# A change to a kernel

A Trainium2 kernel in raw Bass. Each change is traced through the code before it is run; then its result is given, and at the end why.

## The inputs

From the reference program:

~~~python
kernel_name = 'mk_xattn_ffn_d1_seqx_r2_d386d2'
~~~

The reference program's inputs, by name, type and shape:

~~~text
x: float32 [1, 4096, 512]
ctx_2048: float32 [1, 3202, 1024]
mask_BxS2_if0: int32 [1, 3202]
L0_xattn_W_in: float32 [512, 512]
L0_xattn_b_in: float32 [512]
L0_xattn_g_res: float32 [512]
L0_xattn_g_init: float32 [1024]
L0_ffn_w1: float32 [512, 2048]
L0_ffn_b1: float32 [2048]
L0_ffn_w2: float32 [2048, 512]
L0_ffn_b2: float32 [512]
~~~

## The kernel

This version passes the check below. Parts that the changes do not touch are left out, as marked.

~~~python
import math
from contextlib import ExitStack
import concourse.bass as bass
from concourse import mybir
ALU = mybir.AluOpType
ACT = mybir.ActivationFunctionType
F32 = mybir.dt.float32
F32R = mybir.dt.float32r
BF16 = mybir.dt.bfloat16
I32 = mybir.dt.int32
U32 = mybir.dt.uint32
P = 128
S, D, HID = 4096, 512, 2048
CTX, DG = 3202, 1024
TI = 4
GR = P * TI
NG = S // GR
NT = S // P
K = D // P
M = HID // P
XR = 16
SR = 4
R = 4
# ... lines 24 to 27 left out
NA = 2
STEP = BLK - HIST
# ... lines 30 to 33 left out
MJ = 26
WCH = 8
WC = 2048
HB = 4
# ... lines 38 to 40 left out
A = -math.expm1(-0.001)
# ... lines 42 to 44 left out
def wait_apart(engine, sem, value):
    engine.wait_ge(sem, value)
    engine.nop(nofuse=True)
class Tally:
    def __init__(self, sem):
        self.sem, self.n, self.base = sem, 0, 0
    def inc(self, ins):
        ins.then_inc(self.sem, 1)
        self.n += 1
        return self.base + self.n
    def looped(self, i, first, per):
        self.entered, self.per = self.n, per
        self.base = (i - first) * per
# ... lines 58 to 61 left out
def xattn_ffn(nc, x, ctx, mask, w_in, b_in, g_res, g_init, w1, b1, w2, b2, out):
# ... lines 63 to 69 left out
    x1_dram = nc.dram_tensor("x1_part", [NG, P, TI, D], F32, kind="Internal").ap()
    table = nc.dram_tensor("scan_table", [NB * STEP, D], F32, kind="Internal").ap()
    es = ExitStack()
    with es:
        def sb(name, shape, dt=F32):
            return es.enter_context(nc.sbuf_tensor(name, shape, dt))
        def sem(name):
            return es.enter_context(nc.semaphore(name))
        HEAD = 2 * WCH * WC * 4
        KB = 1024
# ... lines 80 to 82 left out
        def place(name, shape, dt=F32, size=0, offset=None):
            where = at[0] if offset is None else offset
            t = nc.alloc_sbuf_tensor_at(name, shape, dt, offset=where)
            if offset is None:
                at[0] += size
            return t
        w_hi_at = at[0]
# ... lines 90 to 101 left out
        x_next = place("x_next", [P, TI, D], F32, 8 * KB)
        n_rows_at = at[0]
        n_rows = place("n_rows", [P, TI, D], F32, 8 * KB)
        g_f32 = place("g_f32", [P, D], F32, 2 * KB)
        h_hi = place("h_hi", [P, HB, GR], F32R, 8 * KB)
        h_lo = place("h_lo", [P, HB, GR], F32R, 8 * KB)
# ... lines 108 to 115 stand in the diff
        win_raw = place("win_raw", [P, K, D], F32, offset=w_hi_at + 4 * WC * 4)
        early_at = [x_next_at]
        def early(name, shape, dt=F32):
            t = place(name, shape, dt, offset=early_at[0])
            n = 2 if dt == BF16 else 4
            for v in shape[1:]:
                n *= v
            early_at[0] += -(-n // 32) * 32
            assert early_at[0] <= x_next_at + 8 * KB
            return t
# ... lines 126 to 131 stand in the diff
        b2_b = sb("b2_b", [P, D])
        g_init_b = sb("g_init_b", [P, D])
# ... lines 134 to 143 stand in the diff
        st_a = sb("st_a", [P, 2, 6])
        mv_a = sb("mv_a", [P, XR, 2])
        va_a = sb("va_a", [P, 2])
# ... lines 147 to 149 left out
        st_b = sb("st_b", [P, TI, 6])
        mv_b = sb("mv_b", [P, TI, 2])
        va_b = sb("va_b", [P, TI])
        rb = sb("rb", [P, TI])
        ss_h = sb("ss_h", [P, R])
        ss_l = sb("ss_l", [P, R])
        ss = sb("ss", [P, R])
        rc = sb("rc", [P, R])
        mask_i = early("mask_i", [P, MJ], I32)
        part_i = early("part_i", [P, 3, MJ], I32)
        part_f = early("part_f", [P, 3, MJ])
        cum_f = early("cum_f", [P, 3, MJ])
        one_row = early("one_row", [P, MJ])
        cum_i = early("cum_i", [P, 3, MJ], I32)
        ia = early("ia", [P, MJ], I32)
        ib = early("ib", [P, MJ], I32)
# ... lines 166 to 173 stand in the diff
        plug_f = early("plug_f", [P, NG, TI])
        plug = sb("plug", [P, NT], I32)
        idx = sb("idx", [P, TI], I32)
        def bank(name):
            return es.enter_context(nc.psum_tensor(name, [P, 512], F32))
# ... lines 179 to 185 stand in the diff
        small_loaded = sem("small_loaded")
        xa_loaded = [sem(f"xa_loaded{i}") for i in range(XR)]
        x1_stored = [sem(f"x1_stored{i}") for i in range(SR)]
        w1_loaded = [sem(f"w1_loaded{i}") for i in range(4)]
        w2_loaded = [sem(f"w2_loaded{i}") for i in range(4)]
# ... lines 191 to 196 stand in the diff
        gathered = [sem(f"gathered{i}") for i in range(TI)]
        out_stored = sem("out_stored")
        consts_made = sem("consts_made")
        mask_cleared = sem("mask_cleared")
        tot_ready = sem("tot_ready")
        tot_summed = sem("tot_summed")
        onehots = sem("onehots")
        counted = sem("counted")
# ... lines 205 to 211 stand in the diff
        mv_a_ready = sem("mv_a_ready")
        ra_ready = sem("ra_ready")
# ... lines 214 to 217 left out
        t_hi = sem("t_hi")
        t_lo = sem("t_lo")
        acc_done = sem("acc_done")
        h_used = sem("h_used")
        acc_read = sem("acc_read")
# ... lines 223 to 227 left out
        sq_done = sem("sq_done")
        rc_ready = sem("rc_ready")
        scaled = sem("scaled")
        l3_ready = sem("l3_ready")
        carried = sem("carried")
# ... lines 233 to 240 left out
        act_self = sem("act_self")
        dve_self = sem("dve_self")
        pool_self = sem("pool_self")
# ... lines 244 to 247 left out
        def _(sp):
# ... lines 249 to 257 left out
            def load_tile(t):
                sp.dma_start(xa(t), x_v[t // TI, :, t % TI, :]).then_inc(xa_loaded[t % XR], 16)
# ... lines 260 to 266 left out
            def block_rows(b):
                return ctx_v[bass.ds(block_start(b), BLK), :].rearrange("(p j) d -> p j d", j=R)
            def load_low_half(b):
                sp.dma_start(cl[:], block_rows(b)[:, :, 0:D]).then_inc(cl_loaded, 16)
            def load_high_half(b, j):
                wait_apart(sp, sq_done, R * b + j - 1)
                sp.dma_start(ch[:, j % 2, :], block_rows(b)[:, j, D:DG]).then_inc(ch_loaded[j % 2], 16)
            def store_block(b, src):
                wait_apart(sp, block_ready, b + 1)
                sp.dma_start(table[bass.ds(STEP * b, STEP), :].rearrange("(p j) d -> p j d", j=R),
                             src[HP:P, :, :]).then_inc(table_stored, 16)
            def load_w1(q):
                c = slice(q * D, (q + 1) * D)
                sp.dma_start(w_raw[:, 0:K, c], w1_v[:, :, c]).then_inc(w1_loaded[q], 16)
# ... lines 281 to 283 left out
            def store_x1(t):
                wait_apart(sp, acc_read, t + 1)
                sp.dma_start(x1_dram[t // TI, :, t % TI, :], xa(t)).then_inc(x1_stored[t % SR], 16)
# ... lines 287 to 330 stand in the diff
            load_w2(3)
# ... lines 332 to 344 stand in the diff
                    load_high_half(NA + g + 1, 0)
                    load_high_half(NA + g + 1, 1)
                    load_low_half(NA + g + 1)
                for i in range(TI):
                    wait_apart(sp, acc_read, NT + TI * g + i + 1)
                    sp.dma_start(out_v[g, :, i, :], x_cur[:, i, :]).then_inc(out_stored, 16)
# ... lines 351 to 359 left out
        def _(pool):
            own = Tally(pool_self)
            def step(ins):
                wait_apart(pool, pool_self, own.inc(ins))
# ... lines 364 to 380 left out
            def scales(t0, n):
                u = slice(t0 % XR, t0 % XR + n)
                wait_apart(pool, mv_a_ready, t0 + n)
                step(pool.tensor_scalar(va_a[:, 0:n], mv_a[:, u, 1], 1.0 + RMS_EPS, LN_EPS * RMS_EPS, ALU.mult, ALU.add))
                step(pool.tensor_tensor(ra[:, u], va_a[:, 0:n], neg_half[:, 0:n], ALU.pow))
                step(pool.tensor_tensor(mr_a[:, 0:n], mv_a[:, u, 0], ra[:, u], ALU.mult))
                pool.tensor_scalar(na_bias[:, u], mr_a[:, 0:n], -1.0, 1.0, ALU.mult, ALU.mult).then_inc(ra_ready, n)
            def low_w1(q, k, high_ready):
                pool.wait_ge(w_hi_done, high_ready)
                r = slice(q * D, (q + 1) * D)
                pool.tensor_tensor(w_lo[:, k, r], w_raw[:, k, r], w_hi[:, k, r].bitcast(F32),
                                   ALU.subtract).then_inc(w1_ready, 1)
            def low_w2(c, q, high_ready):
                pool.wait_ge(w_hi_done, high_ready)
                r = slice(q * D, (q + 1) * D)
                pool.tensor_tensor(w_lo[:, 4 + c, r], w_raw[:, 4 + c, r], w_hi[:, 4 + c, r].bitcast(F32),
                                   ALU.subtract).then_inc(w2_ready, 1)
            def context_scale(b):
                pool.wait_ge(sq_done, R * b + R)
                step(pool.tensor_tensor(ss[:], ss_h[:], ss_l[:], ALU.add))
                step(pool.tensor_scalar(ss[:], ss[:], 1.0 / DG, RMS_EPS, ALU.mult, ALU.add))
                step(pool.tensor_tensor(rc[:], ss[:], neg_half[:], ALU.pow))
                pool.tensor_scalar(rc[:], rc[:], B_COEF, 1.0, ALU.mult, ALU.mult).then_inc(rc_ready, 1)
            def times_g_init(b, j, rows):
                pool.wait_ge(sq_done, R * b + j + 1)
                pool.tensor_tensor(rows[:, j, :], rows[:, j, :], g_init_b[:], ALU.mult).then_inc(g_scaled, 1)
            def gather_indices(g):
                step(pool.tensor_copy(idx[:], plug[:, bass.ds(TI * g, TI)]))
            def add_bias(i):
                step(pool.tensor_tensor(x_next[:, i, :], x_next[:, i, :], b_in_b[:], ALU.add))
            def add_context(g, i, blocks):
                rows = table[0:STEP * blocks, :]
                pool.indirect_dma_start(x_next[:, i, :], None, rows, bass.IndirectOffsetOnAxis(
                    ap=idx[:, i:i + 1].bitcast(U32), axis=0), compute_op=ALU.add).then_inc(gathered[i], 16)
            def group_scale(g):
# ... lines 416 to 424 stand in the diff
                band_part(q)
            pool.sem_inc(consts_made, 1)
            scales(4, 2)
# ... lines 428 to 465 stand in the diff
                for i in range(TI):
# ... lines 467 to 479 stand in the diff
                if prep:
                    gather_indices(g + 1)
                    pool.wait_ge(x_next_loaded, 16 * (g + 2))
# ... lines 483 to 501 left out
        def _(act):
            own = Tally(act_self)
# ... lines 504 to 516 left out
            def high_w2(c):
                act.wait_ge(w2_loaded[c], 16)
                act.activation(w_hi[:, 4 + c, :], w_raw[:, 4 + c, :], ACT.Copy).then_inc(w_hi_done, 1)
# ... lines 520 to 528 left out
                               scale=ra[:, u:u + 1]).then_inc(n_ready, 1)
            def tile_high(t):
# ... lines 531 to 537 stand in the diff
                act.activation(high, rows[:, j, :], ACT.Square, accum_out=ss_l[:, j:j + 1]).then_inc(sq_done, 1)
            def scale_rows(b, rows, js):
                if 0 in js:
                    act.wait_ge(rc_ready, b + 1)
                for j in js:
                    act.wait_ge(g_scaled, R * b + j + 1)
                    act.activation(rows[:, j, :], rows[:, j, :], ACT.Copy, scale=rc[:, j:j + 1]).then_inc(scaled, 1)
            def transposed_high(g, i):
                act.wait_ge(t_done, NT + TI * g + i + 1)
                act.activation(xt_hi[:, :, i * P:(i + 1) * P], t_bank[i % 2][:].rearrange("p (k r) -> p k r", k=K),
                               ACT.Copy).then_inc(t_hi, 1)
            tile_norm(0)
            act.wait_ge(g_res_loaded, 16)
# ... lines 551 to 595 stand in the diff
                    transposed_high(0, 0)
# ... lines 597 to 601 left out
            def group(g, scan, prep):
                first = isinstance(g, int) and g == 0
                for m in range(M):
# ... lines 605 to 608 left out
                    act.wait_ge(h_used, NT + M * g + m - HB + 1)
# ... lines 610 to 626 stand in the diff
                            for j in range(SR):
                                act.wait_ge(x1_stored[j], 16 * NT // SR)
# ... lines 629 to 645 left out
        def _(pe):
            pe.wait_ge(consts_made, 4)
            for k in range(K):
                pe.wait_ge(win_loaded[k // 2], 16)
                for c in range(K):
                    ins = nc.tensor.transpose(acc[k][:, c * P:(c + 1) * P], win_raw[:, c, k * P:(k + 1) * P], ident[:])
# ... lines 652 to 663 stand in the diff
                nc.tensor.matmul(dst, a_hi, b_hi, start=first, stop=False)
                nc.tensor.matmul(dst, a_hi, b_lo, start=False, stop=False)
# ... lines 666 to 687 stand in the diff
                    ins = nc.tensor.matmul(h_bank[0][:, 0:NT], oh_p[:, j, :], oh_q[:, j, :], start=(j == 0), stop=(j == MJ - 1))
# ... lines 689 to 696 stand in the diff
                for k in range(K):
                    ins = nc.tensor.transpose(t_bank[i % 2][:, k * P:(k + 1) * P], n_rows[:, i, k * P:(k + 1) * P], ident[:])
# ... lines 699 to 718 stand in the diff
                if t == 31:
# ... lines 720 to 725 stand in the diff
                if m % 4 == 0:
# ... lines 727 to 730 left out
                if m == 0:
                    pe.wait_ge(t_hi, NT + TI * (g + 1))
                    pe.wait_ge(t_lo, NT + TI * (g + 1))
                for k in range(K):
                    c = slice(m * P, (m + 1) * P)
                    ins = split_product(h_bank[m % 2][:], w_hi[:, k, c], w_lo[:, k, c], xt_hi[:, k, :], xt_lo[:, k, :],
                                        k == 0, k == K - 1)
                ins.then_inc(ffn1_done, 1)
            def ffn2(g, m):
# ... lines 740 to 747 left out
                for i in range(TI):
                    s = slice(i * P, (i + 1) * P)
                    ins = split_product(acc[i][:], h_hi[:, m % HB, s], h_lo[:, m % HB, s], w_hi[:, c, r], w_lo[:, c, r],
                                        m == 0, m == M - 1)
                    if m == M - 1 and i < TI - 1:
                        ins.then_inc(acc_done, 1)
                ins.then_inc(h_used, 1)
            def group(g, scan, prep):
                for m in range(M):
                    if m == M - 1 and prep:
                        transpose_second(g + 1, 0)
                        transpose_second(g + 1, 1)
# ... lines 760 to 767 stand in the diff
                for m in range(M - LAG, M):
# ... lines 769 to 775 left out
        def _(dve):
            own = Tally(dve_self)
            def step(ins):
                dve.wait_ge(dve_self, own.inc(ins))
# ... lines 780 to 782 left out
            def tile_stats(t):
                dve.wait_ge(xa_loaded[t % XR], 16 * (t // XR) + 16)
                wait_apart(dve, dve_self, own.inc(dve.bn_stats(st_a[:, t % 2, :], xa(t))))
# ... lines 786 to 803 stand in the diff
                for j in js:
                    ins = dve.scalar_tensor_tensor(rows[:, j, :], carry, A ** (j + 1), rows[:, j, :], ALU.mult, ALU.add)
                if R - 1 in js:
                    ins.then_inc(block_ready, 1)
# ... lines 808 to 812 left out
            def mask_parts():
# ... lines 814 to 818 left out
                for v in range(3):
                    step(dve.tensor_tensor_scan(cum_f[:, v, :], one_row[:], part_f[:, v, :], 0.0, ALU.mult, ALU.add))
# ... lines 821 to 828 stand in the diff
                step(dve.tensor_tensor(ic[:], cum_f[:, 2, :], ia[:], ALU.add))
# ... lines 830 to 834 left out
            def mask_places():
                step(dve.tensor_copy(fa[:], ia[:]))
                step(dve.tensor_scalar(fa[:], fa[:], -1.0, None, ALU.add))
# ... lines 838 to 843 stand in the diff
                bits(ic[:], ia[:], TI - 1, ALU.bitwise_and)
                step(dve.tensor_tensor(ib[:], ib[:], ic[:], ALU.bitwise_or))
                step(dve.tensor_copy(pos_q[:], ib[:]))
# ... lines 847 to 866 stand in the diff
                for i in range(1, TI):
                    step(dve.tensor_tensor(cnt[:, :, i], cnt[:, :, i], cnt[:, :, i - 1], ALU.add))
# ... lines 869 to 878 stand in the diff
            def second_stats(g, i):
                dve.wait_ge(gathered[i], 16 * (g + 1))
                wait_apart(dve, dve_self, own.inc(dve.bn_stats(st_b[:, i, :], x_next[:, i, :])))
                dve.bn_aggr(mv_b[:, i, :], st_b[:, i, :]).then_inc(mv_b_ready, 1)
            def second_norm(g, i):
                dve.wait_ge(mv_b_ready, TI * (g + 1))
                dve.wait_ge(rb_ready, g + 1)
                if isinstance(g, int) and g == 0:
                    dve.wait_ge(t_done, NT - TI + i + 1)
                else:
                    dve.wait_ge(t_done, NT + TI * g)
                dve.tensor_scalar(n_rows[:, i, :], x_next[:, i, :], mv_b[:, i, 0:1], rb[:, i:i + 1],
                                  ALU.subtract, ALU.mult).then_inc(n_b_ready, 1)
            def transposed_low(g, i):
                dve.wait_ge(t_hi, NT + TI * g + i + 1)
                dve.tensor_tensor(xt_lo[:, :, i * P:(i + 1) * P], t_bank[i % 2][:].rearrange("p (k r) -> p k r", k=K),
# ... lines 895 to 902 stand in the diff
            tile_stats(4)
            tile_stats(5)
            for t in range(NT):
                if t > 0:
# ... lines 907 to 963 stand in the diff
                for m in range(M):
# ... lines 965 to 967 left out
                    dve.wait_ge(gelu_done, CREDIT + M * g + m + 1)
# ... lines 969 to 979 stand in the diff
                        for k in range(K):
                            r = slice(3 * D, 4 * D)
                            dve.tensor_tensor(w_lo[:, k, r], w_raw[:, k, r], w_hi[:, k, r].bitcast(F32),
                                              ALU.subtract).then_inc(w1_late, 1)
# ... lines 984 to 999 left out
                for i in range(TI):
                    if i < TI - 1:
                        dve.wait_ge(acc_done, (TI - 1) * g + i + 1)
                    else:
                        dve.wait_ge(h_used, NT + M * (g + 1))
# ... lines 1005 to 1011 stand in the diff
                own.looped(g, NB - NA, TI)
# ... lines 1013 to 1035 left out
~~~

## The check

Each version is built for the chip and then run in the instruction-level simulator with its race detector on. The run must end, and the outputs must be finite and agree with the reference within bounds. A version can fail by a data race, a semaphore race, a deadlock, NaN or inf, wrong values, a read of memory that it has not written, or a refusal by the build. The simulator fills memory that was never written with NaN and refuses most reads of bytes that still belong to an earlier tile. The race detector takes semaphore waits and drains, with what follows from them, as order. Queue order serves between TensorE's matmuls and transposes, except in the row-tile case below; on another engine it does not order a compute instruction's write after an earlier compute instruction's read, whatever the distance. It also counts as data races, when nothing orders them, two engines on one PSUM bank and 32-partition quadrant, reads included; two matmuls from different row tiles of one tiling mode into one bank and quadrant; and two Pool instructions in which different Q7 cores both read or both write the same 16 partitions, the cores being counted from each operand's start partition. A wait on an engine's compute instruction covers its earlier compute instructions. Most reads of SBUF or PSUM bytes last written under another tensor's name are refused, padding included.

## Change 1, to the kernel above

~~~diff
--- before.py
+++ after.py
@@ -108,8 +108,6 @@
         cl = place("cl", [P, R, D], F32, 8 * KB)
         ch_at = at[0]
         ch = place("ch", [P, 2, D], F32, 4 * KB)
-        l3_hi = place("l3_hi", [P, D], F32R, offset=ch_at)
-        l3_lo = place("l3_lo", [P, D], F32R, offset=ch_at + 2 * KB)
         xa_even = place("xa_even", [P, XR // 2, D], F32, offset=xt_at)
         xa_odd = place("xa_odd", [P, XR // 2, D], F32, offset=w_hi_at + 6 * WC * 4)
         oh_p = place("oh_p", [P, MJ, P], BF16, offset=w_hi_at + 5 * WC * 4)
@@ -126,6 +124,7 @@
         oh_q = early("oh_q", [P, MJ, NT], BF16)
         ch_all = place("ch_all", [P, R, D], F32, offset=x_cur_at)
         cl_next = place("cl_next", [P, R, D], F32, offset=w_lo_at + 5 * WC * 4)
+        ch_next = place("ch_next", [P, R, D], F32, offset=w_hi_at)
         def xa(t):
             return (xa_odd if t // 8 % 2 else xa_even)[:, t % 8, :]
         b_in_b = sb("b_in_b", [P, D])
@@ -134,10 +133,9 @@
         ident = sb("ident", [P, P])
         tri = early("tri", [P, P])
         ones = early("ones", [P, P])
-        band = early("band", [P, P])
-        band_hi = sb("band_hi", [P, P], F32R)
-        band_lo = sb("band_lo", [P, P], F32R)
+        band = sb("band", [P, P])
         iota_p = early("iota_p", [P, P])
+        iota_b = early("iota_b", [P, P], BF16)
         b1_c = sb("b1_c", [P, M])
         g_res_c = sb("g_res_c", [P, K])
         neg_half = sb("neg_half", [P, TI])
@@ -166,8 +164,8 @@
         ic = early("ic", [P, MJ], I32)
         fa = early("fa", [P, MJ])
         fb = early("fb", [P, MJ])
-        pos_p = early("pos_p", [P, MJ])
-        pos_q = early("pos_q", [P, MJ])
+        pos_p = early("pos_p", [P, MJ], BF16)
+        pos_q = early("pos_q", [P, MJ], BF16)
         cnt = early("cnt", [P, NG, TI])
         row_tot = early("row_tot", [P, NG])
         grp = early("grp", [P, NG])
@@ -179,7 +177,8 @@
         t_bank = [bank(f"t_bank{i}") for i in range(2)]
         h_bank = [bank(f"h_bank{i}") for i in range(2)]
         acc = [bank(f"acc{i}") for i in range(TI)]
-        first_bank = [t_bank[0], t_bank[1], acc[2], acc[3]]
+        first_bank = [t_bank[0], t_bank[1], acc[2]]
+        p_bank = [acc[0], acc[1], h_bank[1]]
         mask_loaded = sem("mask_loaded")
         win_loaded = [sem(f"win_loaded{i}") for i in range(2)]
         g_res_loaded = sem("g_res_loaded")
@@ -191,6 +190,7 @@
         cl_loaded = sem("cl_loaded")
         cl_next_loaded = sem("cl_next_loaded")
         ch_all_loaded = sem("ch_all_loaded")
+        ch_next_loaded = sem("ch_next_loaded")
         ch_loaded = [sem(f"ch_loaded{i}") for i in range(2)]
         table_stored = sem("table_stored")
         x_next_loaded = sem("x_next_loaded")
@@ -205,7 +205,6 @@
         cnt_ready = sem("cnt_ready")
         cnt_summed = sem("cnt_summed")
         plug_ready = sem("plug_ready")
-        band_ready = sem("band_ready")
         win_t = sem("win_t")
         win_hi_done = sem("win_hi_done")
         win_lo_done = sem("win_lo_done")
@@ -287,44 +286,43 @@
             def wait_x1(t):
                 wait_apart(sp, x1_stored[t % SR], 16 * (t // SR + 1))
             sp.sem_inc(table_stored, STORED)
-            for t in range(1, 6):
+            for t in range(1, 8):
                 load_tile(t)
             wait_apart(sp, zeroed, 2)
             load_first_rows(ch_all, slice(D, DG), ch_all_loaded)
+            load_tile(8)
             load_first_rows(cl, slice(0, D), cl_loaded)
-            for t in range(6, XR):
-                load_tile(t)
+            load_tile(9)
+            sp.dma_start(ch_next[:], block_rows(1)[:, :, D:DG]).then_inc(ch_next_loaded, 16)
+            sp.dma_start(cl_next[:], block_rows(1)[:, :, 0:D]).then_inc(cl_next_loaded, 16)
             for t in range(NT):
                 if t > 0:
                     store_x1(t - 1)
-                if t >= 3:
-                    wait_x1(t - 3)
-                    if t - 3 + XR < NT:
-                        load_tile(t - 3 + XR)
-                if t == 4:
-                    sp.dma_start(cl_next[:], block_rows(1)[:, :, 0:D]).then_inc(cl_next_loaded, 16)
-                if t == 8:
-                    wait_apart(sp, sq_done, R)
-                    sp.dma_start(ch_all[:], block_rows(1)[:, :, D:DG]).then_inc(ch_all_loaded, 16)
-                if t == 15:
+                if t + 10 < NT:
+                    if t + 10 >= XR:
+                        wait_x1(t + 10 - XR)
+                    load_tile(t + 10)
+                if t == 16:
                     store_block(0, cl)
-                if t == 17:
+                if t == 18:
+                    wait_apart(sp, plug_ready, 1)
+                    for j in range(TI):
+                        wait_x1(j)
+                    sp.dma_start(x_next[:], x1_dram[0, :, :, :]).then_inc(x_next_loaded, 16)
+                if t == 20:
                     wait_apart(sp, table_stored, STORED + 16)
                     load_low_half(NA)
-                if t == 19:
-                    wait_apart(sp, plug_ready, 1)
-                    wait_apart(sp, band_ready, 1)
-                    sp.dma_start(x_next[:], x1_dram[0, :, :, :]).then_inc(x_next_loaded, 16)
+                if t == 21:
+                    store_block(1, cl_next)
                 if t == 22:
-                    store_block(1, cl_next)
                     load_high_half(NA, 0)
                     load_high_half(NA, 1)
-                if t == 25:
+                if t == 26:
                     wait_apart(sp, table_stored, STORED + 16 * 2)
                     load_w2(1)
-                if t == 27:
+                if t == 28:
                     load_w1(2)
-                if t == 29:
+                if t == 30:
                     load_w1(3)
             store_x1(NT - 1)
             load_w2(2)
@@ -332,13 +330,14 @@
             for t in range(NT - SR, NT):
                 wait_x1(t)
             def group(g, scan, more, prep):
+                if scan:
+                    b = NA + g
+                    load_high_half(b, 2)
+                    load_high_half(b, 3)
                 if prep:
                     wait_apart(sp, x_cur_ready, g + 1)
                     sp.dma_start(x_next[:], x1_dram[g + 1, :, :, :]).then_inc(x_next_loaded, 16)
                 if scan:
-                    b = NA + g
-                    load_high_half(b, 2)
-                    load_high_half(b, 3)
                     store_block(b, cl)
                 if more:
                     wait_apart(sp, table_stored, STORED + 16 * (NA + g + 1))
@@ -416,9 +415,9 @@
                 wait_apart(pool, mv_b_ready, TI * (g + 1))
                 step(pool.tensor_scalar(va_b[:], mv_b[:, :, 1], LN_EPS, 1.0, ALU.add, ALU.mult))
                 pool.tensor_tensor(rb[:], va_b[:], neg_half[:], ALU.pow).then_inc(rb_ready, 1)
-            scales(0, 1)
             pool.memset(cl[:], 0.0).then_inc(zeroed, 1)
             pool.memset(ch_all[:], 0.0).then_inc(zeroed, 1)
+            scales(0, 1)
             scales(1, 1)
             scales(2, 2)
             for q in range(HP):
@@ -428,38 +427,44 @@
             for t in range(NT):
                 if t % 2 == 0 and t + 6 < NT:
                     scales(t + 6, 2)
-                if t == 3:
+                if t == 5:
                     pool.wait_ge(small_loaded, 16 * 4)
-                if 3 <= t <= 6:
-                    times_g_init(0, t - 3, cl)
-                if t == 6:
+                if 5 <= t <= 8:
+                    times_g_init(0, t - 5, cl)
+                if t == 8:
                     context_scale(0)
-                if t in (8, 9):
+                if 9 <= t <= 12:
+                    times_g_init(1, t - 9, cl_next)
+                if t == 12:
+                    context_scale(1)
+                if t in (13, 14):
                     for k in (0, 1):
-                        low_w1(0, 2 * (t - 8) + k, 1)
-                if 10 <= t <= 13:
-                    times_g_init(1, t - 10, cl_next)
-                if t == 13:
-                    context_scale(1)
-                if t in (15, 16):
+                        low_w1(0, 2 * (t - 13) + k, 1)
+                if t in (16, 17):
                     for q in (0, 1):
-                        low_w2(0, 2 * (t - 15) + q, 2)
-                if t in (19, 20):
-                    for k in (0, 1):
-                        low_w1(1, 2 * (t - 19) + k, 3)
-                if t == 20:
+                        low_w2(0, 2 * (t - 16) + q, 2)
+                if t == 19:
                     pool.wait_ge(plug_ready, 1)
                     gather_indices(0)
                     pool.wait_ge(x_next_loaded, 16)
-                if t in (21, 22):
-                    add_bias(2 * (t - 21))
-                    add_bias(2 * (t - 21) + 1)
+                if t in (20, 21):
+                    add_bias(2 * (t - 20))
+                    add_bias(2 * (t - 20) + 1)
                 if t == 23:
                     wait_apart(pool, table_stored, STORED + 16 * 2)
                     for i in range(TI):
                         add_context(0, i, 2)
+                if t in (26, 27):
+                    for k in (0, 1):
+                        low_w1(1, 2 * (t - 26) + k, 3)
             group_scale(0)
+            for q in range(4):
+                low_w2(1, q, 4)
             def group(g, scan, prep):
+                if scan:
+                    for j in range(R):
+                        times_g_init(NA + g, j, cl)
+                    context_scale(NA + g)
                 pool.wait_ge(n_b_ready, TI * (g + 1))
                 if not isinstance(g, int) or g > 0:
                     pool.wait_ge(out_stored, 16 * TI * g)
@@ -467,13 +472,6 @@
                     ins = pool.tensor_tensor(x_cur[:, i, :], x_next[:, i, :], b2_b[:], ALU.add)
                 ins.then_inc(x_cur_ready, 1)
                 first = isinstance(g, int) and g == 0
-                if first:
-                    for q in range(4):
-                        low_w2(1, q, 4)
-                if scan:
-                    for j in range(R):
-                        times_g_init(NA + g, j, cl)
-                    context_scale(NA + g)
                 if first:
                     for k in range(K):
                         low_w1(2, k, 5)
@@ -531,7 +529,7 @@
                 act.wait_ge(t_done, t + 1)
                 if t >= HB:
                     act.wait_ge(h_used, t - HB + 1)
-                act.activation(h_hi[:, t % HB, :], first_bank[t % 4][:], ACT.Copy).then_inc(t_hi, 1)
+                act.activation(h_hi[:, t % HB, :], first_bank[t % 3][:], ACT.Copy).then_inc(t_hi, 1)
             def squares(b, j, high, rows):
                 v = own.inc(act.activation(high, high, ACT.Square, accum_out=ss_h[:, j:j + 1]))
                 act.wait_ge(act_self, v)
@@ -551,45 +549,47 @@
             for k in range(K):
                 act.wait_ge(win_t, k + 1)
                 act.activation(win_hi[:, k, :], acc[k][:], ACT.Copy, scale=g_res_c[:, k:k + 1]).then_inc(win_hi_done, 1)
+            tile_high(0)
             tile_norm(1)
-            tile_high(0)
             for v, src in ((g_init_b, g_init[0:D]), (b_in_b, b_in), (b2_b, b2)):
                 act.dma_start(v[:], src.rearrange("(a n) -> a n", a=1).to_broadcast([P, D])).then_inc(small_loaded, 16)
             act.dma_start(b1_c[:], b1.rearrange("(m p) -> p m", p=P),
                           allow_slow_non_contiguous=True).then_inc(small_loaded, 16)
+            tile_high(1)
             tile_norm(2)
-            tile_high(1)
             for t in range(NT):
                 if t + 2 < NT:
                     tile_high(t + 2)
                 if t + 3 < NT:
                     tile_norm(t + 3)
-                if t == 1:
+                if t == 8:
                     load_w1(0)
-                if t == 6:
+                if t == 11:
                     load_w2(0)
-                if t == 11:
+                if t == 15:
                     load_w1(1)
-                if 3 <= t <= 6:
-                    if t == 3:
+                if 5 <= t <= 8:
+                    if t == 5:
                         act.wait_ge(ch_all_loaded, 32)
                         act.wait_ge(cl_loaded, 32)
-                    squares(0, t - 3, ch_all[:, t - 3, :], cl)
-                if t == 7:
+                    squares(0, t - 5, ch_all[:, t - 5, :], cl)
+                if 9 <= t <= 12:
+                    if t == 9:
+                        act.wait_ge(ch_next_loaded, 16)
+                        act.wait_ge(cl_next_loaded, 16)
+                    squares(1, t - 9, ch_next[:, t - 9, :], cl_next)
+                if t in (10, 11):
+                    scale_rows(0, cl, (2 * (t - 10), 2 * (t - 10) + 1))
+                if t == 13:
                     high_w1(0)
-                if t in (8, 9):
-                    scale_rows(0, cl, (2 * (t - 8), 2 * (t - 8) + 1))
-                if 10 <= t <= 13:
-                    if t == 10:
-                        act.wait_ge(ch_all_loaded, 48)
-                        act.wait_ge(cl_next_loaded, 16)
-                    squares(1, t - 10, ch_all[:, t - 10, :], cl_next)
-                if t == 14:
+                if t in (14, 15):
+                    scale_rows(1, cl_next, (2 * (t - 14), 2 * (t - 14) + 1))
+                if t == 16:
                     high_w2(0)
-                if t in (15, 16):
-                    scale_rows(1, cl_next, (2 * (t - 15), 2 * (t - 15) + 1))
-                if t == 18:
+                if t == 20:
                     high_w1(1)
+                if t == 29:
+                    high_w2(1)
                 if t == 30:
                     for j in range(SR):
                         act.wait_ge(x1_stored[j], 16 * 24 // SR)
@@ -610,17 +610,16 @@
                     act.activation(h_hi[:, m % HB, :], h_bank[m % 2][:], ACT.Gelu, bias=b1_c[:, m:m + 1])
                     act.wait_ge(h_split, ONE + M * g + m)
                     act.activation(g_f32[:], h_bank[m % 2][:], ACT.Gelu, bias=b1_c[:, m:m + 1]).then_inc(gelu_done, 1)
-                    if scan and 1 <= m < 1 + R:
-                        j, b = m - 1, NA + g
-                        act.wait_ge(ch_loaded[j % 2], 16 * (2 * g + j // 2 + 1))
-                        if j == 0:
-                            act.wait_ge(cl_loaded, 16 * (b + 1))
-                        squares(b, j, ch[:, j % 2, :], cl)
-                    if scan and m == 6:
+                    if scan and m <= 2:
+                        b = NA + g
+                        for j in ((0, 1), (2,), (3,))[m]:
+                            act.wait_ge(ch_loaded[j % 2], 16 * (2 * g + j // 2 + 1))
+                            if j == 0:
+                                act.wait_ge(cl_loaded, 16 * (b + 1))
+                            squares(b, j, ch[:, j % 2, :], cl)
+                    if scan and m == 4:
                         scale_rows(NA + g, cl, range(R))
                     if first:
-                        if m == 0:
-                            high_w2(1)
                         if m == 5:
                             high_w1(2)
                         if m == 7:
@@ -652,12 +651,12 @@
                 ins.then_inc(win_t, 1)
             def transpose_first(t):
                 pe.wait_ge(n_ready, t + 1)
-                if t >= 4:
-                    pe.wait_ge(t_lo, t - 3)
-                elif t >= 2:
+                if t >= 3:
+                    pe.wait_ge(t_lo, t - 2)
+                elif t == 2:
                     pe.wait_ge(win_lo_done, K)
                 for k in range(K):
-                    ins = nc.tensor.transpose(first_bank[t % 4][:, k * P:(k + 1) * P],
+                    ins = nc.tensor.transpose(first_bank[t % 3][:, k * P:(k + 1) * P],
                                               n_rows[:, t % TI, k * P:(k + 1) * P], ident[:])
                 ins.then_inc(t_done, 1)
             def split_product(dst, a_hi, a_lo, b_hi, b_lo, first, final):
@@ -666,22 +665,22 @@
                 return nc.tensor.matmul(dst, a_lo, b_hi, start=False, stop=final)
             def project(t):
                 pe.wait_ge(t_lo, t + 1)
-                if t >= 2:
-                    pe.wait_ge(acc_read, t - 1)
+                if t >= 3:
+                    pe.wait_ge(acc_read, t - 2)
                 for k in range(K):
                     c = slice(k * P, (k + 1) * P)
                     if t == 0:
                         pe.wait_ge(win_hi_done, k + 1)
                         pe.wait_ge(win_lo_done, k + 1)
-                    ins = split_product(acc[t % 2][:], h_hi[:, t % HB, c], h_lo[:, t % HB, c],
+                    ins = split_product(p_bank[t % 3][:], h_hi[:, t % HB, c], h_lo[:, t % HB, c],
                                         win_hi[:, k, :], win_lo[:, k, :], k == 0, k == K - 1)
                 ins.then_inc(h_used, 1)
-            def carry(b, dst):
+            def carry(b, rows, dst):
                 pe.wait_ge(l3_ready, b + 1)
-                split_product(dst, band_hi[:], band_lo[:], l3_hi[:], l3_lo[:], True, True).then_inc(carried, 1)
+                nc.tensor.matmul(dst, band[:], rows[:, R - 1, :], start=True, stop=True).then_inc(carried, 1)
             def mask_totals():
                 pe.wait_ge(tot_ready, 1)
-                nc.tensor.matmul(h_bank[1][:, 0:3], tri[:], part_f[:, :, 0], start=True, stop=True).then_inc(tot_summed, 1)
+                nc.tensor.matmul(h_bank[0][:, 64:67], tri[:], part_f[:, :, 0], start=True, stop=True).then_inc(tot_summed, 1)
             def count_positions():
                 pe.wait_ge(onehots, 3)
                 for j in range(MJ):
@@ -689,8 +688,8 @@
                 ins.then_inc(counted, 1)
             def count_before():
                 pe.wait_ge(cnt_ready, 1)
-                nc.tensor.matmul(h_bank[1][:, 0:NG], tri[:], row_tot[:], start=True, stop=True)
-                nc.tensor.matmul(h_bank[1][:, 64:64 + NG], ones[:], row_tot[:], start=True, stop=True).then_inc(cnt_summed, 1)
+                nc.tensor.matmul(h_bank[0][:, 64:64 + NG], tri[:], row_tot[:], start=True, stop=True)
+                nc.tensor.matmul(h_bank[0][:, 96:96 + NG], ones[:], row_tot[:], start=True, stop=True).then_inc(cnt_summed, 1)
             def transpose_second(g, i):
                 pe.wait_ge(n_b_ready, TI * g + i + 1)
                 pe.wait_ge(t_lo, NT + TI * g + i - 1)
@@ -699,20 +698,22 @@
                 ins.then_inc(t_done, 1)
             transpose_first(0)
             transpose_first(1)
-            for t in range(NT):
+            project(0)
+            transpose_first(2)
+            for t in range(1, NT):
                 if t + 2 < NT:
                     transpose_first(t + 2)
-                if t == 1:
+                if t == 3:
                     mask_totals()
-                if t == 8:
+                if t == 12:
                     count_positions()
-                if t == 10:
+                if t == 14:
+                    pe.wait_ge(consts_made, 5)
+                    carry(0, cl, acc[3][:])
+                if t == 15:
                     count_before()
-                if t == 12:
-                    pe.wait_ge(band_ready, 1)
-                    carry(0, h_bank[0][:])
-                if t == 19:
-                    carry(1, h_bank[0][:])
+                if t == 18:
+                    carry(1, cl_next, acc[3][:])
                 if t == 30:
                     transpose_second(0, 0)
                     transpose_second(0, 1)
@@ -720,6 +721,7 @@
                     transpose_second(0, 2)
                     transpose_second(0, 3)
                 project(t)
+            pe.wait_ge(acc_read, NT - 2)
             pe.wait_ge(block_ready, NA)
             def ffn1(g, m):
                 pe.wait_ge(gelu_done, M * g + m + 1)
@@ -760,8 +762,8 @@
                     ffn1(g, m)
                     if m >= LAG:
                         ffn2(g, m - LAG)
-                    if scan and m == 8:
-                        carry(NA + g, t_bank[0][:])
+                    if scan and m == 6:
+                        carry(NA + g, cl, t_bank[0][:])
                 if prep:
                     transpose_second(g + 1, 2)
                     transpose_second(g + 1, 3)
@@ -786,18 +788,19 @@
                 dve.bn_aggr(mv_a[:, t % XR, :], st_a[:, t % 2, :]).then_inc(mv_a_ready, 1)
             def tile_low(t):
                 dve.wait_ge(t_hi, t + 1)
-                dve.tensor_tensor(h_lo[:, t % HB, :], first_bank[t % 4][:], h_hi[:, t % HB, :].bitcast(F32),
+                dve.tensor_tensor(h_lo[:, t % HB, :], first_bank[t % 3][:], h_hi[:, t % HB, :].bitcast(F32),
                                   ALU.subtract).then_inc(t_lo, 1)
             def tile_add(t):
                 dve.wait_ge(h_used, t + 1)
-                dve.tensor_tensor(xa(t), acc[t % 2][:], xa(t), ALU.add).then_inc(acc_read, 1)
+                dve.tensor_tensor(xa(t), p_bank[t % 3][:], xa(t), ALU.add).then_inc(acc_read, 1)
             def scan_row(b, rows, j):
                 if j == 1:
                     dve.wait_ge(scaled, R * b + R)
-                step(dve.scalar_tensor_tensor(rows[:, j, :], rows[:, j - 1, :], A, rows[:, j, :], ALU.mult, ALU.add))
-            def split_last(rows):
-                step(dve.tensor_copy(l3_hi[:], rows[:, R - 1, :]))
-                dve.tensor_tensor(l3_lo[:], rows[:, R - 1, :], l3_hi[:].bitcast(F32), ALU.subtract).then_inc(l3_ready, 1)
+                ins = dve.scalar_tensor_tensor(rows[:, j, :], rows[:, j - 1, :], A, rows[:, j, :], ALU.mult, ALU.add)
+                if j == R - 1:
+                    ins.then_inc(l3_ready, 1)
+                else:
+                    step(ins)
             def add_carry(b, carry, rows, js):
                 if 0 in js:
                     dve.wait_ge(carried, b + 1)
@@ -821,8 +824,9 @@
                 dve.tensor_copy(part_f[:, :, 0], cum_f[:, :, MJ - 1]).then_inc(tot_ready, 1)
             def mask_positions():
                 dve.wait_ge(tot_summed, 1)
-                step(dve.tensor_tensor(cum_f[:], cum_f[:], h_bank[1][:, 0:3].unsqueeze(2).to_broadcast([P, 3, MJ]), ALU.add))
+                step(dve.tensor_tensor(cum_f[:], cum_f[:], h_bank[0][:, 64:67].unsqueeze(2).to_broadcast([P, 3, MJ]), ALU.add))
                 step(dve.tensor_copy(cum_i[:], cum_f[:]))
+            def mask_carries():
                 bits(ia[:], cum_i[:, 0, :], 11, ALU.logical_shift_right)
                 step(dve.tensor_tensor(ib[:], cum_f[:, 1, :], ia[:], ALU.add))
                 bits(ia[:], ib[:], 11, ALU.logical_shift_right)
@@ -838,6 +842,8 @@
                 step(dve.tensor_scalar(fb[:], fa[:], 0.0, float(S), ALU.is_lt, ALU.mult))
                 step(dve.tensor_tensor(fa[:], fa[:], fb[:], ALU.add))
                 step(dve.tensor_scalar(ia[:], fa[:], -1.0, float(S), ALU.max, ALU.min))
+            def mask_rows():
+                step(dve.tensor_copy(iota_b[:], iota_p[:]))
                 bits(ib[:], ia[:], 2, ALU.arith_shift_right, P - 1, ALU.bitwise_and)
                 step(dve.tensor_copy(pos_p[:], ib[:]))
                 bits(ib[:], ia[:], 9, ALU.arith_shift_right, 2, ALU.logical_shift_left)
@@ -847,20 +853,16 @@
             def one_hots_p(j0, j1):
                 n = j1 - j0
                 dve.tensor_tensor(oh_p[:, j0:j1, :], pos_p[:, j0:j1].unsqueeze(2).to_broadcast([P, n, P]),
-                                  iota_p[:].unsqueeze(1).to_broadcast([P, n, P]), ALU.is_equal).then_inc(onehots, 1)
+                                  iota_b[:].unsqueeze(1).to_broadcast([P, n, P]), ALU.is_equal).then_inc(onehots, 1)
             def one_hots_q():
                 dve.tensor_tensor(oh_q[:], pos_q[:].unsqueeze(2).to_broadcast([P, MJ, NT]),
-                                  iota_p[:, 0:NT].unsqueeze(1).to_broadcast([P, MJ, NT]), ALU.is_equal).then_inc(onehots, 1)
-            def low_w_in():
+                                  iota_b[:, 0:NT].unsqueeze(1).to_broadcast([P, MJ, NT]), ALU.is_equal).then_inc(onehots, 1)
+            def low_w_in(ks):
                 dve.wait_ge(g_res_loaded, 16)
-                for k in range(K):
+                for k in ks:
                     dve.wait_ge(win_hi_done, k + 1)
                     dve.scalar_tensor_tensor(win_lo[:, k, :], acc[k][:], g_res_c[:, k:k + 1], win_hi[:, k, :].bitcast(F32),
                                              ALU.mult, ALU.subtract).then_inc(win_lo_done, 1)
-            def split_band():
-                dve.wait_ge(consts_made, 5)
-                step(dve.tensor_copy(band_hi[:], band[:]))
-                dve.tensor_tensor(band_lo[:], band[:], band_hi[:].bitcast(F32), ALU.subtract).then_inc(band_ready, 1)
             def count_rows():
                 dve.wait_ge(counted, 1)
                 step(dve.tensor_scalar(cnt[:].rearrange("p g i -> p (g i)"), h_bank[0][:, 0:NT], 1.0, None, ALU.min))
@@ -869,10 +871,10 @@
                 dve.tensor_copy(row_tot[:], cnt[:, :, TI - 1]).then_inc(cnt_ready, 1)
             def finish_plug():
                 dve.wait_ge(cnt_summed, 1)
-                step(dve.tensor_copy(grp[:], h_bank[1][:, 64:64 + NG]))
+                step(dve.tensor_copy(grp[:], h_bank[0][:, 96:96 + NG]))
                 step(dve.tensor_tensor_scan(fa[:, 0:NG], one_row[:, 0:NG], grp[:], -1.0, ALU.mult, ALU.add))
                 step(dve.tensor_tensor(fa[:, 0:NG], fa[:, 0:NG], grp[:], ALU.subtract))
-                step(dve.tensor_tensor(fa[:, 0:NG], fa[:, 0:NG], h_bank[1][:, 0:NG], ALU.add))
+                step(dve.tensor_tensor(fa[:, 0:NG], fa[:, 0:NG], h_bank[0][:, 64:64 + NG], ALU.add))
                 step(dve.tensor_tensor(plug_f[:], cnt[:], fa[:, 0:NG].unsqueeze(2).to_broadcast([P, NG, TI]), ALU.add))
                 dve.tensor_scalar(plug[:], plug_f[:].rearrange("p g i -> p (g i)"), 0.0, float(OFF), ALU.max, ALU.add).then_inc(plug_ready, 1)
             LOW = 2047
@@ -895,8 +897,9 @@
                                   xt_hi[:, :, i * P:(i + 1) * P].bitcast(F32), ALU.subtract).then_inc(t_lo, 1)
             tile_stats(0)
             tile_stats(1)
-            low_w_in()
+            low_w_in((0, 1))
             tile_low(0)
+            low_w_in((2, 3))
             tile_stats(2)
             tile_stats(3)
             tile_low(1)
@@ -907,57 +910,54 @@
                     tile_add(t - 1)
                 if t + 2 < NT:
                     tile_low(t + 2)
-                if t == 0:
+                if t == 1:
                     mask_parts()
+                if t == 4:
+                    mask_positions()
+                if t == 5:
+                    mask_carries()
+                if t == 6:
+                    mask_places()
+                if t == 7:
+                    mask_rows()
+                if t == 8:
+                    one_hots_q()
+                if t == 9:
+                    one_hots_p(0, MJ // 2)
+                if t == 10:
+                    one_hots_p(MJ // 2, MJ)
+                if t == 12:
+                    scan_row(0, cl, 1)
+                    scan_row(0, cl, 2)
+                if t == 13:
+                    scan_row(0, cl, 3)
+                    count_rows()
+                if t == 15:
+                    add_carry(0, acc[3][:], cl, range(R))
+                if t == 16:
+                    scan_row(1, cl_next, 1)
+                    scan_row(1, cl_next, 2)
+                    finish_plug()
+                if t == 17:
+                    scan_row(1, cl_next, 3)
+                if t == 19:
+                    add_carry(1, acc[3][:], cl_next, (0, 1))
+                if t == 20:
+                    add_carry(1, acc[3][:], cl_next, (2, 3))
                 if t + 6 < NT:
                     tile_stats(t + 6)
-                if t == 2:
-                    mask_positions()
-                if t == 3:
-                    mask_places()
-                    one_hots_q()
-                if t == 4:
-                    one_hots_p(0, MJ // 2)
-                if t == 5:
-                    one_hots_p(MJ // 2, MJ)
-                if t == 6:
-                    split_band()
-                if t == 9:
-                    count_rows()
-                if t == 11:
-                    scan_row(0, cl, 1)
-                    scan_row(0, cl, 2)
-                    scan_row(0, cl, 3)
-                    split_last(cl)
-                if t == 12:
-                    finish_plug()
-                if t == 13:
-                    add_carry(0, h_bank[0][:], cl, (0, 1))
-                if t == 14:
-                    add_carry(0, h_bank[0][:], cl, (2, 3))
-                if t == 17:
-                    scan_row(1, cl_next, 1)
-                    scan_row(1, cl_next, 2)
-                if t == 18:
-                    scan_row(1, cl_next, 3)
-                    split_last(cl_next)
-                if t == 20:
-                    add_carry(1, h_bank[0][:], cl_next, (0, 1))
-                if t == 21:
-                    add_carry(1, h_bank[0][:], cl_next, (2, 3))
-                if t in (26, 27):
-                    second_stats(0, 2 * (t - 26))
-                    second_stats(0, 2 * (t - 26) + 1)
                 if t == 28:
-                    second_norm(0, 0)
-                    second_norm(0, 1)
+                    for i in range(TI):
+                        second_stats(0, i)
                 if t == 29:
-                    second_norm(0, 2)
+                    for i in range(TI):
+                        second_norm(0, i)
                 if t == 30:
-                    second_norm(0, 3)
+                    transposed_low(0, 0)
+                    transposed_low(0, 1)
                 if t == 31:
-                    for i in range(TI):
-                        transposed_low(0, i)
+                    transposed_low(0, 2)
+                    transposed_low(0, 3)
             tile_add(NT - 1)
             def group(g, scan, prep):
                 first = isinstance(g, int) and g == 0
@@ -969,11 +969,10 @@
                     dve.wait_ge(h_used, NT + M * g + m - HB + 1)
                     dve.tensor_tensor(h_lo[:, m % HB, :], g_f32[:], h_hi[:, m % HB, :].bitcast(F32),
                                       ALU.subtract).then_inc(h_split, 1)
-                    if scan and m == 7:
+                    if scan and m == 5:
                         for j in range(1, R):
                             scan_row(NA + g, cl, j)
-                        split_last(cl)
-                    if scan and m == 9:
+                    if scan and m == 7:
                         add_carry(NA + g, t_bank[0][:], cl, range(R))
                     if first and m == 10:
                         dve.wait_ge(w_hi_done, 7)
@@ -1005,7 +1004,7 @@
                     dve.tensor_tensor(x_cur[:, i, :], acc[i][:], x_cur[:, i, :], ALU.add).then_inc(acc_read, 1)
             group(0, True, True)
             with dve.Fori(1, NB - NA) as g:
-                own.looped(g, 1, R + TI)
+                own.looped(g, 1, R - 2 + TI)
                 group(g, True, True)
             own.left(NB - NA - 1)
             with dve.Fori(NB - NA, NG - 1) as g:
~~~

### Trace

1. The diff, hunk by hunk.
- `l3_hi`, `l3_lo` go. `ch_next` (8 KB) is placed at `w_hi_at`.
- `band` becomes an `sb` tensor, `band_hi/lo` go, and BF16 `iota_b`, `pos_p`, `pos_q` are early tiles.
- `first_bank` shrinks to three banks. `p_bank` is acc[0], acc[1], h_bank[1]. `ch_next_loaded` is added and `band_ready` removed.
- SP: tile loads run ten ahead, with `wait_x1(t + 10 - XR)` in place of `wait_x1(t - 3)`. Stores, x_next and weight loads move.
- Pool: memsets, `times_g_init`, `context_scale` and low halves move.
- ACT: squares(0) run at t=5..8, squares(1) at t=9..12, `scale_rows(0)` at t=10,11.
- PE: bank rotations change, carry is one fp32 matmul to acc[3], mask results share h_bank[0].
- DVE: `scan_row` increments `l3_ready`, mask work is spread out, and the loop tally is R-2+TI.

2. Space. The early area loses `band` (512 B) and gains `iota_b` (256 B), while two tiles narrow, so its assert is safer. The `sb` tensors lose 1024 B and gain 512 B. `ch_next` fills bytes of w_hi slot 0. `high_w1(0)` at ACT t=13 follows `squares(1, 3, ...)` at t=12. ACT-to-ACT order needs a wait: `squares` waits on `act_self` after its first part, and what `high_w1` waits on lies in omitted lines, so no fault is drawn. `ch_next` is written by its DMA under its own name, and `act.wait_ge(ch_next_loaded, 16)` precedes the read.

3. Does BF16 spoil the one-hots? `pos_p` is masked by P-1, and iota reaches 127. `pos_q` reaches about 32. BF16 holds all integers to 256, so equality stays exact. Closed.

4. Does an x_next load overwrite live early tiles? It waits for `plug_ready`, which follows the DVE chain through `cnt_summed`. `count_before` follows carry(0), which waits `consts_made` 5, so the Pool constants are finished. `band` no longer lies there. Closed.

5. First-pass banks. transpose_first(2) writes acc[2] after `win_lo_done` K, and the low half itself waits for the high half. transpose_first(3) writes t_bank[0] after `t_lo` 1. project(3) writes acc[0] after `acc_read` 1. A middle trip, t=16: project uses p_bank[1] and waits `acc_read` 14, which covers tile 13, the bank's previous tile. The last, t=31, also uses acc[1] and waits 29, covering tile 28. transpose_second(0,0) waits `t_lo` 31, covering tile 30 in t_bank[0]. Closed.

6. h_bank[0] and acc[3]. mask_totals writes columns 64:67; the DVE read at t=4 precedes the `onehots` increments that count_positions waits for. count_before waits `cnt_ready`, after count_rows read the bank. acc[3] is written by carry(0) after `l3_ready` 1. carry(1) waits `l3_ready` 2, issued at DVE t=17 after the t=15 reads. Closed.

7. Carry operands. fp32 `band` and `rows[:, R-1, :]` are SBUF operands with 512 output columns, one bank. The row is complete by `l3_ready`, and `add_carry` waits `carried` before changing it. A looped DVE trip steps rows 1 and 2 (2 = R-2) plus TI statistics, matching `own.looped(g, 1, R - 2 + TI)`. Closed.

8. SP store counting. A store increments `x1_stored[t % SR]` by 16 with SR = 4, and `wait_x1(t)` asks for `16 * (t // SR + 1)`. In the old loop, trip t issued store t-1 and then waited for store t-3. The next store on the same semaphore, t+1, came at trip t+2, after that wait, so one store at most was in flight per semaphore.

9. The new loop by hand. Trips 0 to 5 load tiles 10 to 15, and `t + 10 >= XR` is false, so no x1 wait occurs. They issue stores 0 to 4. Trip 6 issues store 5, then runs `wait_x1(0)`: x1_stored[0] >= 16. Store 0 and store 4 both increment x1_stored[0], and both have been issued. Can anything prove store 0 complete before store 4 was issued? `store_x1` waits only for `acc_read` 5, a compute count. Tile 4 occupies another xa slot, so compute never needs store 0. Nothing orders them.

10. Consequence. The Trainium skill's DMA page says each engine posts its own share of the 16, that completion is not FIFO per issuing engine, and that two DMAs in flight sharing a semaphore can satisfy a wait early. Eight increments from store 0 and eight from store 4 would meet 16. Middle trip 15 waits for store 9 on x1_stored[1] >= 48, with store 13 (same semaphore) already issued at trip 14. The pattern repeats. At t=18, waits for stores 0..3 ask for only 16 after later stores have been issued. This is likely a semaphore race at the first wait, trip 6.

11. The `ss_h` and `ss_l` buffers. Formerly `scale_rows(0)` (waiting `rc_ready` 1) preceded squares(1). Now ACT t=9 runs `squares(1, 0, ...)`, writing `ss_h[:, 0:1]`, and t=10 runs row 1 before `scale_rows(0)`. Pool reads `ss_h[:], ss_l[:]` in `context_scale(0)` at t=8. Does a wait order that read before the ACT write? tile_norm(12) needs the scale of tile 12, produced by `scales(12, 2)` at Pool t=6; even tile_norm(13) is served there. ch_next and cl_next load without a Pool gate, and PE first waits for work after this Pool step at t=12. The printed code has no order, so this is a data race too.

12. `rc` itself: `context_scale(1)` waits `sq_done` 8, and squares(1,3) at t=12 follows the scale_rows(0) reads at t=10,11. Closed.

13. Deadlock. PE t=14 carry needs the DVE scan at t=13, which needs project(12) and transposes up to tile 15, all issued earlier. DVE t=29 second_norm needs `t_done` 32; transpose_first(31) runs at PE t=29 before project(29). PE t=31's transpose_second(0,2) needs `t_lo` 33, from DVE t=30. No cycle appears. `low_w2(1)` follows group_scale(0), after Pool's wait for both table stores, so cl_next is free.

14. Ranking. Two likely faults stand. The x1_stored wait at SP trip 6 comes after tile 5 is added. The ss_h write at ACT t=9 needs transpose 11, issued after project(8), and so comes later. The likely store semaphore ambiguity is met first, with the ss_h data race behind it. The forecast is a semaphore race.

Verdict before the run: it fails with a semaphore race (chance of passing: 4 in 100).

### Result

The version failed with a data race.

~~~text
RaceCondition: Single-core race (core 0)
READ(ss_h) without proper synchronization with prior op WRITE(ss_h) which is Activation instruction #45, but this READ is only synchronized with Activation instructions through #43.
Prior Instruction I-1388 : ACT Activation wait:S[cl_next_loaded]>=16 out=[dt.float32@ch_next_71_set:[[2048, 128], [1, 512]], dt.float32@ss_h_set:[[4, 128], [1, 1]]] in=[dt.float32@ch_next_71_set:[[2048, 128], [1, 512]], 0, 1, 0] func=ActivationFunctionType.Square  update:S[act_self]++1
Current Instruction I-684 :  PL TensorTensor wait:S[sq_done]>=4 out=[dt.float32@ss_set:[[4, 128], [1, 4]]] in=[dt.float32@ss_h_set:[[4, 128], [1, 4]], dt.float32@ss_l_set:[[4, 128], [1, 4]]] op=AluOpType.add  update:S[pool_self]++1
~~~

## Trying a fix

Step 11 found it: I-1388, Activation #45, is `squares(1, 0, ...)` writing `ss_h`; Pool's I-684, `context_scale(0)`, waits only `sq_done` 4. ACT must wait `rc_ready` 1 first. Steps 9 and 10's shared `x1_stored` gets each store ordered behind its predecessor there.

~~~diff
--- before.py
+++ after.py
@@ -282,4 +282,6 @@
                     .then_inc(w2_loaded[c], 16)
             def store_x1(t):
+                if t >= SR:
+                    wait_x1(t - SR)
                 wait_apart(sp, acc_read, t + 1)
                 sp.dma_start(x1_dram[t // TI, :, t % TI, :], xa(t)).then_inc(x1_stored[t % SR], 16)
@@ -576,4 +578,5 @@
                 if 9 <= t <= 12:
                     if t == 9:
+                        act.wait_ge(rc_ready, 1)
                         act.wait_ge(ch_next_loaded, 16)
                         act.wait_ge(cl_next_loaded, 16)
~~~

`rc_ready` 1 comes after Pool's reads of `ss_h` and `ss_l`. Pool reaches it after `scales(14, 2)`, whose DVE statistics need `tile_high(11)`, issued by ACT before the new wait, so no cycle forms. Each store's increments now follow those of store t - SR, which also covers ACT's count at t=30. Counts and space are unchanged. The main risk is a further fault in left-out lines that the first report hid. Chance of passing: 82 in 100.

The patched version passed the check.

The pass confirms that the two hunks together satisfy the check (not run on a chip); no run tested the `x1_stored` hunk alone. The added wait cures the race. It waits for the finished `rc`, later than the reads alone need, so block 1's first squares no longer overlap the rest of `context_scale(0)`. SP gives up overlapping stores that share a semaphore; loads stay ten tiles ahead.

## Why change 1 failed

The deciding rule is the check's: between different engines, only waits and drains, with what follows from them, order accesses. The Trainium skill's architecture overview agrees: engines run in parallel, and unsynchronized access to one memory is a real hazard. Formerly `scale_rows(0)`, at t=8 and 9, took `rc_ready` before block 1's squares began at t=10. A chip is exposed as well: a late Pool read could mix block 1's sum into block 0's scale (not run).

The trace in hindsight. Step 11 found the reported pair, but step 14 ranked it behind the `x1_stored` finding of steps 9 and 10. Those steps counted correctly. An increment that a wait did not count is safe when ordered after the wait or after the increments it counted.

The failing run stopped on the data race, and the patched version orders the stores.

Step 14 compared what must come before SP's wait with what must come before ACT's write. That puts neither event before the other, so "met first" did not follow, and the ranking gave no ground for forecasting the semaphore race over the data race.

Two smaller statements are too broad. Step 11 says that `ch_next` and `cl_next` load without a Pool gate, but SP issues both loads after `wait_apart(sp, zeroed, 2)`; that wait covers Pool's work only through its two memsets, which come before `context_scale(0)`, so the finding stands. Step 1's `acc[3]` holds for the first pass only; in the groups `carry` writes `t_bank[0]`.

To carry over. When a later block's production moves ahead of the wait for the earlier block's consumer, check the small accumulators as well as the large tiles: a compute instruction's first overwrite of each reused one must be ordered after that consumer's last read, by waits or drains, with what follows from them, or the later block needs its own buffer.
